# A change to a kernel

A Trainium2 kernel in raw Bass. Each change is traced through the code before it is run; then its result is given, and at the end why.

## The inputs

From the reference program:

~~~python
kernel_name = 'mk_gnn_ffn_d1_gnn_r32_45f451'
~~~

The reference program's inputs, by name, type and shape:

~~~text
x: float32 [3125, 256]
src: int32 [50000]
dst: int32 [50000]
edge_weight: float32 [50000]
L0_gnn_W1: float32 [256, 256]
L0_gnn_b1: float32 [256]
L0_gnn_W2: float32 [256, 256]
L0_gnn_b2: float32 [256]
L0_gnn_eps: float32 [1]
L0_gnn_offset: float32 [256]
L0_gnn_scale: float32 [256]
L0_ffn_Wr: float32 [256, 8]
L0_ffn_br: float32 [8]
L0_ffn_ln_g: float32 [8, 256]
L0_ffn_ln_b: float32 [8, 256]
L0_ffn_W1: float32 [8, 256, 1024]
L0_ffn_b1: float32 [8, 1024]
L0_ffn_W2: float32 [8, 1024, 256]
L0_ffn_b2: float32 [8, 256]
~~~

## The kernel

This version passes the check below. Parts that the changes do not touch are left out, as marked.

~~~python
from contextlib import ExitStack
import numpy as np
import concourse.bass as bass
from concourse import mybir
ALU = mybir.AluOpType
ACT = mybir.ActivationFunctionType
AX_X = mybir.AxisListType.X
F32 = mybir.dt.float32
F16 = mybir.dt.float16
BF16 = mybir.dt.bfloat16
I32 = mybir.dt.int32
U32 = mybir.dt.uint32
P = 128
def moe_gnn_program(nc, x, src, dst, edge_weight, gW1, gb1, gW2, gb2, geps, goffset, gscale,
                    Wr, br, ln_g, ln_b, W1, b1, W2, b2, sum_d):
    N, D = x.shape
    E = src.shape[0]
    NE, _, H = W1.shape
    KC, HC = D // P, H // P
    NT = (N + P - 1) // P
    LAST = N - (NT - 1) * P
    NB = NT
# ... lines 23 to 44 stand in the diff
    FT = (N * KTOP + NE * (P - 1)) // P
    XR = 4
    FT += -FT % XR
    WSCALE = 32.0
    WE = 2 * KC * H
    assert WE == 2 * HC * D
    PREP2 = 3
# ... lines 52 to 58 stand in the diff
        def sb(name, shape, dt):
            return ctx.enter_context(nc.sbuf_tensor(name, shape, dt))
        def sem(name):
            return ctx.enter_context(nc.semaphore(name))
        bank = [ctx.enter_context(nc.psum_tensor(f"bank{i}", [P, 512], F32)) for i in range(8)]
        Wall = sb("Wall", [P, 2 * NE * WE], F16)
        RA = sb("RA", [P, (NT + 1) * D], F32)
        RB = sb("RB", [P, NT * D], F32)
# ... lines 67 to 69 left out
        def f32view(t, at, n):
            return t[:, 2 * at:2 * (at + n)].bitcast(F32)
        def w2_part(e, a, part):
            pieces = Wall[:, W2BASE + e * WE + a * 2 * H:W2BASE + e * WE + (a + 1) * 2 * H]
# ... lines 74 to 81 stand in the diff
        at = w2f + PREP2 * WE // 2
# ... lines 83 to 88 left out
        at = 0
# ... lines 90 to 94 left out
        for k in range(3):
            spread_d.append(f32view(Wall, at, RG * NB)[0:NB, :].rearrange("p (t b) -> p t b", b=NB))
# ... lines 97 to 116 stand in the diff
        pos_i, pos_j = (f32view(Wall, at + k * P, P).bitcast(I32) for k in range(1, 3))
        at += 3 * P
        blk_h = f32view(Wall, at, (EC + 1) // 2).bitcast(F16)[:, 0:EC]
# ... lines 120 to 149 stand in the diff
        for q in range(2):
# ... lines 151 to 160 left out
        aggT, h1T, xT = ([rec_all[:, (2 * k + q) * D:(2 * k + q + 1) * D] for q in range(2)] for k in range(3))
# ... lines 162 to 168 stand in the diff
        iota_h = sb("iota_h", [P, 256], F16)
        tile_at = sb("tile_at", [P, NT], F32)
        part_i = sb("part_i", [P, 1], F32)
# ... lines 172 to 178 stand in the diff
        b1T = sb("b1T", [P, NE * HC], F32)
# ... lines 180 to 186 left out
        eps1 = sb("eps1", [P, 1], F32)
# ... lines 188 to 190 left out
        rstd = sb("rstd", [P, NT], F32)
        nmr = sb("nmr", [P, NT], F32)
# ... lines 193 to 199 stand in the diff
        at += 96
        room_i, room_f = small[:, at:at + 33].bitcast(I32), small[:, at + 34:at + 67]
# ... lines 202 to 208 stand in the diff
        rt = gbuf[:, :, :].rearrange("p a d -> p (a d)")
# ... lines 210 to 214 left out
        topv = rslice(3, 2 * NT).rearrange("p (k t) -> p k t", k=2)
# ... lines 216 to 221 stand in the diff
        r_posf = rslice(2, RC)
# ... lines 223 to 236 left out
        code_row = sem("code_row")
        steps_ready = sem("steps_ready")
        spread_built = sem("spread_built")
# ... lines 240 to 245 stand in the diff
        stats_done = sem("stats_done")
# ... lines 247 to 254 left out
        act_step = sem("act_step")
        pool_step = sem("pool_step")
        xl_scaled = sem("xl_scaled")
        xl_done = sem("xl_done")
        eps_ready = sem("eps_ready")
        acc_set = sem("acc_set")
        xl_stored = sem("xl_stored")
# ... lines 262 to 268 left out
        bias_mm = sem("bias_mm")
        payload_set = sem("payload_set")
        hot_built = sem("hot_built")
        words_built = sem("words_built")
        sort_built = sem("sort_built")
        sort_mm = sem("sort_mm")
        recs_taken = sem("recs_taken")
        gathered = [sem(f"gathered{j}") for j in range(RING)]
        sw_built = sem("sw_built")
        agg_mm = sem("agg_mm")
        agg_added = sem("agg_added")
# ... lines 280 to 285 left out
        t_out = sem("t_out")
# ... lines 287 to 320 left out
        block = ctx.enter_context(nc.Block())
        FULL = (NT - 1) * P
        STORES = 16 * 2 * (NT // G + 1)
        def groups(c):
            return (CH[c] + RG - 1) // RG
# ... lines 326 to 341 stand in the diff
        def _(sp):
# ... lines 343 to 345 left out
            for a, t in ((src, e_key), (dst, e_idx), (edge_weight, ew)):
                sp.dma_start(t[0:EREST, EFULL:EC], a[EFULL * P:E].rearrange("(p c) -> p c", c=1)).then_inc(edges_in, 16)
# ... lines 348 to 364 left out
            for g in range(NT // G):
# ... lines 366 to 374 stand in the diff
                    sp.dma_start(rows[N:N + P, h * P:(h + 1) * P], zrow).then_inc(spare_zeroed, 16)
            sp.wait_ge(xl_stored, 16 * (NT // G + 1))
            sp.wait_ge(acc_set, NT // G)
# ... lines 378 to 381 left out
            sp.dma_start(x1[:, 0:XEARLY, :], x[0:XEARLY * P, :].rearrange("(t p) d -> p t d", p=P)).then_inc(x_early, 16)
# ... lines 383 to 423 left out
        def _(pool):
            steps = [0]
            def link(ins):
                steps[0] += 1
                ins.then_inc(pool_step, 1)
                pool.wait_ge(pool_step, steps[0])
# ... lines 430 to 447 left out
            link(pool.affine_select(out=upto[:, :], in_=upto[:, :], compare_op=ALU.is_ge, fill=0.0, base=0,
# ... lines 449 to 477 stand in the diff
                pool.wait_ge(recs_taken, c + 1)
                for t in range(T0[c], T0[c] + CH[c]):
                    if t >= RING:
# ... lines 481 to 487 stand in the diff
            for g in range(NT // G):
# ... lines 489 to 491 left out
                rows = x1[:, G * g:G * (g + 1), :]
# ... lines 493 to 523 left out
        def _(pe):
# ... lines 525 to 537 left out
            def starts_of_blocks(c):
                pe.wait_ge(totals_ready, c + 1)
                mm(ranks[0:NB, 160:161], above[0:NB, 0:NB], incl[:, CH[c] - 1:CH[c]], start=True, stop=True).then_inc(block_starts, 1)
            def ends_of_pairs(c):
                pe.wait_ge(pairs_ready, c + 1)
# ... lines 543 to 549 stand in the diff
                w = len(cols) * NB
# ... lines 551 to 567 left out
                if 0 <= i - at["place"] < groups(c):
                    places(c, i - at["place"])
            def sort_step(c, k):
                n, s = T0[c] + k, (T0[c] + k) % SR
# ... lines 572 to 607 stand in the diff
                if j:
                    pe.wait_ge(w_done, j)
                for hc in range(HC // 2):
                    for kc in range(KC):
                        w = kc * H + (HC // 2 * a + hc) * P
# ... lines 613 to 639 stand in the diff
                        ln_b_product(CONV_AT[i + 1])
            pe.wait_ge(agg_added, STEPS)
# ... lines 642 to 762 left out
        def _(act):
            act.nop().then_inc(gelu_done, 4)
# ... lines 765 to 794 stand in the diff
                               scale=biasT[:, 64 + KC * e + a:65 + KC * e + a]).then_inc(w_hi, 1)
            def w2_high(e, a, load):
                act.wait_ge(staged, 16 * (load + 1))
# ... lines 798 to 808 stand in the diff
            for n in range(-2, NT + 2 * G + 3):
                t = n + 2
                if 0 <= t < NT:
# ... lines 812 to 818 stand in the diff
                    if t >= 2:
                        act.wait_ge(lg_mm, t - 1)
                    act.activation(xT[t % 2], bank[5 + t % 2][:, 0:D], ACT.Copy).then_inc(r_out, 1)
# ... lines 822 to 882 left out
        def _(dve):
            steps = [0]
            def link(ins):
                steps[0] += 1
                ins.then_inc(dve_step, 1)
                dve.wait_ge(dve_step, steps[0])
# ... lines 889 to 909 left out
            def bases(c):
# ... lines 911 to 922 left out
                link(dve.scalar_tensor_tensor(out=pairs_n, in0=last_n, scalar=1.0, in1=first_n, op0=ALU.add, op1=ALU.subtract))
# ... lines 924 to 948 stand in the diff
                n, w = sum(groups(j) for j in range(c)) + k, len(cols)
# ... lines 950 to 955 left out
            def take_places(c, k):
# ... lines 957 to 959 left out
                dve.tensor_reduce(pos_f[:, cols[0]:cols[-1] + 1], bank[4 + n % 2][:, 0:w * NB].rearrange("p (t b) -> p t b", b=NB),
                                  AX_X, ALU.max).then_inc(place_taken, 1)
            def lanes(c):
                C, c0 = CH[c], T0[c]
# ... lines 964 to 972 stand in the diff
                    column_hots(c, i)
# ... lines 974 to 981 left out
                if 0 <= i - at["spread"] < groups(c):
                    spread(c, i - at["spread"])
                if 0 <= i - at["take"] < groups(c):
# ... lines 985 to 1000 left out
            def coefficients(nth, lo, hi):
                dve.wait_ge(root_done, nth)
                refine(rstd[:, lo:hi], lnt[:, 2, lo:hi], lnt[:, 1, lo:hi])
                link(dve.scalar_tensor_tensor(out=nmr[:, lo:hi], in0=lnt[:, 0, lo:hi], scalar=-0.5, in1=rstd[:, lo:hi],
# ... lines 1005 to 1023 stand in the diff
                    spread(0, k)
                take_places(0, k)
            lanes(0)
            for h, (lo, hi) in enumerate(((0, 2 * G), (2 * G, NT))):
                for t in range(lo, hi):
                    if t % G == 0:
                        dve.wait_ge(x_group[t // G], 32 if t // G == NT // G - 1 else 16)
                    dve.bn_stats(stats[:, t, :], x_in[:, t, :]).then_inc(stats_done, 1)
                dve.wait_ge(stats_done, hi)
# ... lines 1033 to 1097 stand in the diff
                dve.scalar_tensor_tensor(out=Wall[:, e * WE + (KC + a) * H:e * WE + (KC + a + 1) * H],
# ... lines 1099 to 1103 left out
                dve.tensor_tensor(b1T[:, at:at + HC // 2], biasT[:, at:at + HC // 2],
                                  bank[7][:, 0:HC // 2], ALU.add).then_inc(w_done, 1)
            def w2_low(e, a, n):
                dve.wait_ge(w_hi, n + 1)
                dve.scalar_tensor_tensor(out=w2_part(e, a, 1), in0=w2_staged(a), scalar=WSCALE, in1=w2_part(e, a, 0),
                                         op0=ALU.mult, op1=ALU.subtract).then_inc(w_done, 1)
            def late(j):
                w2_low(LATE[j // 2], j % 2, len(CONV) + j)
# ... lines 1112 to 1118 stand in the diff
                    if c + 2 < NCH:
                        rank_part(c + 2, i - 2)
                    if c + 1 < NCH:
# ... lines 1122 to 1132 stand in the diff
                            w1_low(CONV_AT[i])
# ... lines 1134 to 1334 left out
~~~

## The check

Each version is built for the chip and then run in the instruction-level simulator with its race detector on. The run must end, and the outputs must be finite and agree with the reference within bounds. A version can fail by a data race, a semaphore race, a deadlock, NaN or inf, wrong values, a read of memory that it has not written, or a refusal by the build. The simulator fills memory that was never written with NaN and refuses most reads of bytes that still belong to an earlier tile.

## Change 1, to the kernel above

~~~diff
--- before.py
+++ after.py
@@ -23,22 +23,25 @@
     EC = (E + P - 1) // P
     EFULL = E // P
     EREST = E - EFULL * P
-    CH = (72, 96, 110, EC - 278)
+    CH = (79, 104, 104, EC - 287)
     NCH = len(CH)
     T0 = [sum(CH[:c]) for c in range(NCH)]
-    SN = [(C + NB - 1 + 1) // 2 * 2 for C in CH]
+    SN = [-(-(C + NB - 1) // 4) * 4 for C in CH]
     SB = [sum(SN[:c]) for c in range(NCH)]
     STEPS = sum(SN)
     CMAX = max(CH) + max(CH) % 2
-    assert CMAX <= P
+    assert max(SN) <= P
     RG = 20
     RING = 32
-    LEAD = 3
+    LEAD = 6
+    SWR = 8
+    LAG = 4
     SR = 8
-    BASE = NB + 1
-    KMID = NT // 2 + 1
-    KOFF = KMID * P
-    BIG = 32768.0
+    PACK = 4
+    KOFF = (NT // 2 + 1) * P
+    BIG = float(1 << 20)
+    SHIFT = 14
+    XSCALE = 1024.0
     KTOP = 2
     LN_EPS, GNN_EPS = 1e-5, 1e-10
     RC = KTOP * NT
@@ -52,7 +55,7 @@
     LATE = (4, 5, 6, 7, 3)
     G = 5
     assert NT % G == 0
-    xl_d = nc.dram_tensor("xl_d", (N, D), F32, kind="Internal").ap()
+    xl_d = nc.dram_tensor("xl_d", (N, 2 * D), F16, kind="Internal").ap()
     xn_d = nc.dram_tensor("xn_d", (N + P, D), F32, kind="Internal").ap()
     biasrow_d = nc.dram_tensor("biasrow_d", (3, (NE + 1) * D), BF16, kind="Internal").ap()
     with ExitStack() as ctx:
@@ -74,8 +77,8 @@
             return pieces.rearrange("p (c two d) -> p c two d", two=2, d=D)[:, :, part, :]
         w2f = W2BASE // 2
         x_in = f32view(Wall, w2f, NT * D).rearrange("p (t d) -> p t d", d=D)
-        xl = f32view(Wall, w2f + NT * D, NT * D).rearrange("p (t d) -> p t d", d=D)
-        ring = f32view(Wall, 2 * w2f - RING * D, RING * D)
+        x_parts = f32view(Wall, w2f + NT * D, NT * D).bitcast(F16).rearrange("p (t d) -> p t d", d=2 * D)
+        ring = f32view(Wall, 2 * w2f - RING * D, RING * D).bitcast(F16)
         acc = RA[:, :].rearrange("p (t d) -> p t d", d=D)
         h2, xn = acc, acc
         x1 = RB[:, :].rearrange("p (t d) -> p t d", d=D)
@@ -97,20 +100,14 @@
             at += RG * NB
         incl, base = (f32view(Wall, at + k * P, P)[0:NB, :] for k in range(2))
         at += 2 * P
-        PAY = 5
+        PAY = 4
         epay = f32view(Wall, at, EC * PAY).rearrange("p (c k) -> p c k", k=PAY)
         e16 = f32view(Wall, at, EC * PAY).bitcast(F16).rearrange("p (c k two) -> p c k two", k=PAY, two=2)
-        eb16 = f32view(Wall, at, EC * PAY).bitcast(BF16).rearrange("p (c k two) -> p c k two", k=PAY, two=2)
-        nwords, wwords = e16[:, :, 2, :], eb16[:, :, 3, :]
         at += EC * PAY
         lo_hot = f32view(Wall, at, SR * P // 2).bitcast(F16).rearrange("p (s n) -> p s n", s=SR)
         at += SR * P // 2
-        lo_node = f32view(Wall, at, SR * P).rearrange("p (s n) -> p s n", s=SR)
-        at += SR * P
-        lo_wt = f32view(Wall, at, SR * P).rearrange("p (s n) -> p s n", s=SR)
-        at += SR * P
-        lo_rest = f32view(Wall, at, SR * P // 2).bitcast(BF16).rearrange("p (s n) -> p s n", s=SR)
-        at += SR * P // 2
+        lo_word = f32view(Wall, at, SR * 2 * P).rearrange("p (s k n) -> p s k n", s=SR, k=2)
+        at += SR * 2 * P
         hi16 = f32view(Wall, at, SR * P // 2).bitcast(F16).rearrange("p (s n) -> p s n", s=SR)
         at += SR * P // 2
         pos_f = f32view(Wall, at, P)
@@ -120,30 +117,46 @@
         at += (EC + 1) // 2
         blk_i = f32view(Wall, at, EC).bitcast(I32)
         at += EC
-        k_up = f32view(Wall, at, EC)
+        off_zero = f32view(Wall, at, EC)
         at += EC
+        w_s = f32view(Wall, at, EC)
+        at += EC
+        idx_s, idx_t = (f32view(Wall, at + k * P, P) for k in range(2))
+        tile_hot = [f32view(Wall, at + k * P, P) for k in range(2, 4)]
+        at += 4 * P
         sel = f32view(Wall, at, P).bitcast(F16)[0:NB, :]
         at += P
         after = f32view(Wall, at, P).bitcast(F16)[0:NB, :]
         at += P
-        row25 = f32view(Wall, at, 256)[0:1, :]
-        at += 256
-        step_v = f32view(Wall, at, 256)[0:1, :]
-        at += 256
+        row_b, row_t = (f32view(Wall, at + k * P, P)[0:1, :] for k in range(2))
+        row_i = f32view(Wall, at + 2 * P, P)[0:1, :].bitcast(I32)
+        at += 3 * P
         small25 = f32view(Wall, at, 64)[0:NB, :]
         at += 64
         assert at <= w2f
-        rank_s, rank_e, first_n, last_n, pairs_n, some_n, ends_n, starts_n, delta_n, code_n, down_n = (
-            small25[:, k:k + 1] for k in range(11))
+        rank_s, first_n, last_n, pairs_n, some_n, ends_n, starts_n, delta_n, shift_n, down_n = (
+            small25[:, k:k + 1] for k in range(10))
         first_i, last_i = (small25[:, k:k + 1].bitcast(I32) for k in range(12, 14))
-        code_h = small25[:, 14:15].bitcast(F16)[:, 0:1]
+        down_h, delta_h = (small25[:, k:k + 1].bitcast(F16)[:, 0:1] for k in range(14, 16))
+        tile_col = f32view(Wall, at, 1)
+        w_max = f32view(Wall, at + 1, 2)
+        w_top = f32view(Wall, at + 3, 1)[0:1, :]
+        w_exp = f32view(Wall, at + 4, 2).bitcast(I32)
+        at += 8
+        assert at <= w2f
         rec_all = gbuf[:, :, :].rearrange("p a d -> p (a d)")
         rec_i = rec_all[:, 0:EC].bitcast(I32)
-        rec_f = rec_all[:, EC:3 * EC].rearrange("p (c k) -> p c k", k=2)
-        assert 3 * EC + STEPS // 2 <= 8 * D
-        step_tab = rec_all[0:1, 3 * EC:3 * EC + STEPS // 2].bitcast(I32)
-        iota_c = RB[:, NT * D - BASE * P // 2:NT * D].bitcast(F16)
-        XEARLY = (NT * D - BASE * P // 2) // D
+        rec_key, rec_w, rec_r = (rec_all[:, EC + k * STEPS:EC + (k + 1) * STEPS] for k in range(3))
+        at = EC + 3 * STEPS
+        at += at % 2
+        above_big = rec_all[:, at:at + P // 2].bitcast(BF16)
+        iota_k = rec_all[:, at + P // 2:at + P].bitcast(F16)
+        assert at + P <= 8 * D
+        SWF = SWR * 2 * P // 2
+        TABF = STEPS // PACK
+        XEARLY = (NT * D - SWF - 2 * TABF) // D
+        Sw = RB[:, NT * D - SWF:NT * D].bitcast(F16).rearrange("p (s k n) -> p s k n", s=SWR, k=2)
+        blk_tab, slot_tab = (RB[0:1, NT * D - SWF - k * TABF:NT * D - SWF - (k - 1) * TABF].bitcast(I32) for k in (1, 2))
         xs = [RA[:, q * D:(q + 1) * D] for q in range(XR)]
         at = XR * D
         xhi, xlo, hhi, hlo, h32, ysb = [], [], [], [], [], []
@@ -162,7 +175,6 @@
         ident = sb("ident", [P, P], F32)
         ones = sb("ones", [P, P], F32)
         above = sb("above", [P, P], F32)
-        above_big = sb("above_big", [P, P], F16)
         upto = sb("upto", [32, 32], F32)
         iota_i = RA[:, 0:256].bitcast(I32)
         iota_f = sb("iota_f", [P, P], F32)
@@ -172,7 +184,9 @@
         zero_h = sb("zero_h", [P, 256], F16)
         one_h = sb("one_h", [P, 1], F16)
         one_b = sb("one_b", [3, P], BF16)
-        Sw = sb("Sw", [P, 4, P], F32)
+        w_scale = sb("w_scale", [P, 1], F32)
+        w_back = sb("w_back", [P, 1], F32)
+        small = sb("small", [P, 4 * P], F32)
         exp_tab = sb("exp_tab", [1, FT // XR], I32)
         exp_row = sb("exp_row", [1, FT + XR + FT // XR], F32)
         biasT = sb("biasT", [P, P], F32)
@@ -193,7 +207,6 @@
         mean1 = sb("mean1", [P, NT], F32)
         warm = sb("warm", [P, 1], F32)
         ends = sb("ends", [P, 1], F32)
-        small = Sw[:, :, :].rearrange("p s n -> p (s n)")
         stats = small[:, 0:NT * 6].rearrange("p (t s) -> p t s", s=6)
         at = NT * 6
         cnt, cprev, first = (small[:, at + 32 * k:at + 32 * (k + 1)] for k in range(3))
@@ -202,7 +215,6 @@
         at += 68
         past = small[0:32, at:at + P].bitcast(F16)
         assert at + P <= 4 * P
-        gate = sb("gate", [P, 2, NT], F32)
         rows_in = stage[:, 0:P]
         e_key, e_idx = (stage[:, (k + 1) * 400:(k + 1) * 400 + EC].bitcast(I32) for k in range(2))
         ew = stage[:, 1200:1200 + EC]
@@ -216,6 +228,7 @@
         topi = rslice(4, 2 * NT).rearrange("p (k t) -> p k t", k=2)
         r_ok = rslice(5, NT)
         r_e = rslice(6, NT)
+        gate = rt[:, 900:900 + 2 * NT].rearrange("p (k t) -> p k t", k=2)
         r_oh = rt[:, 1400:1400 + NE * RC // 2].bitcast(F16)
         r_cum = rt[:, 1600:1600 + NE * RC // 2].bitcast(F16)
         r_pos = rt[:, 0:NE * RC]
@@ -240,6 +253,18 @@
         place_mm = sem("place_mm")
         place_taken = sem("place_taken")
         eps_in = sem("eps_in")
+        x_read = sem("x_read")
+        w_peak = sem("w_peak")
+        w_rows = sem("w_rows")
+        w_tops = sem("w_tops")
+        scale_ready = sem("scale_ready")
+        scale_mm = sem("scale_mm")
+        hi_rows = sem("hi_rows")
+        sw_hi = sem("sw_hi")
+        idx_out = sem("idx_out")
+        idx_turned = sem("idx_turned")
+        idx_back = sem("idx_back")
+        idx_mm = sem("idx_mm")
         x1_cleared = sem("x1_cleared")
         x_early = sem("x_early")
         x_late = sem("x_late")
@@ -326,16 +351,18 @@
         def group_cols(c, k):
             return range(k * RG, min((k + 1) * RG, CH[c]))
         def sort_tick(c, k):
-            return 1 + k * (CH[c] - 9) // CH[c + 1]
+            return 1 + k * (CH[c] - 14) // CH[c + 1]
+        def records_tick(c):
+            return sort_tick(c, CH[c + 1] - 1) + LAG + 2
         def rank_ticks(c):
             n = groups(c)
             return dict(total=n + 2, start=n + 4, base=n + 6, ends=n + 8, codes=n + 10, row=n + 12, table=n + 14,
-                        spread=n + 7, place=n + 9, take=n + 10, words=n + 15 if n < 4 else 2 * n + 11)
+                        spread=n + 11, place=n + 13, take=n + 14, words=2 * n + 15)
         CONV = [(e, k, a) for e in range(NE) for k in range(2 if e < PREP2 else 1) for a in range(2)]
         CONV_LOAD = {}
         for e, k, a in CONV:
             CONV_LOAD.setdefault((e, k), len(CONV_LOAD))
-        CONV_AT = {4 + 6 * j: j for j in range(len(CONV))}
+        CONV_AT = {4 + 11 * j // 2: j for j in range(len(CONV))}
         assert max(CONV_AT) < SN[-1]
         LATE_AT = {2 + 4 * j: j for j in range(2 * (len(LATE) - 1))}
         @block.sync
@@ -366,9 +393,9 @@
                 sp.wait_ge(xl_done, G * (g + 1))
                 full = G - 1 if g == NT // G - 1 else G
                 at = g * G * P
-                sp.dma_start(xl_d[at:at + full * P, :].rearrange("(t p) d -> p t d", p=P), xl[:, G * g:G * g + full, :]
+                sp.dma_start(xl_d[at:at + full * P, :].rearrange("(t p) d -> p t d", p=P), x_parts[:, G * g:G * g + full, :]
                              ).then_inc(xl_stored, 16)
-            sp.dma_start(xl_d[FULL:N, :], xl[0:LAST, NT - 1, :]).then_inc(xl_stored, 16)
+            sp.dma_start(xl_d[FULL:N, :], x_parts[0:LAST, NT - 1, :]).then_inc(xl_stored, 16)
             zrow = zero_h[:, :].bitcast(F32)
             for rows in (xn_d, sum_d):
                 for h in range(KC):
@@ -449,29 +476,27 @@
                                     pattern=[[1, 32]], channel_multiplier=-1))
             link(pool.tensor_scalar(above_big[:, :], ident[:, :], BIG, None, ALU.mult))
             link(pool.tensor_tensor(above_big[:, :], above_big[:, :], above[:, :], ALU.add))
+            link(pool.tensor_scalar(iota_k[:, :], iota_h[:, 0:P], float(P), None, ALU.add))
             link(pool.iota(iota_i[:, 0:1], [[1, 1]], base=0, channel_multiplier=1))
             link(pool.tensor_copy(part_i[:, :], iota_i[:, 0:1]))
             link(pool.tensor_scalar(down_n, part_i[0:NB, :], -1.0, float(NB), ALU.mult, ALU.add))
-            link(pool.tensor_copy(row25[:, 1:256], iota_h[0:1, 0:255]))
-            link(pool.tensor_scalar(row25[:, 1:256], row25[:, 1:256], float(BASE), float(NB), ALU.mult, ALU.add))
+            link(pool.tensor_copy(down_h, down_n))
             pool.memset(zero_h[:, :], 0.0)
             link(pool.memset(rows_in, 0.0))
             pool.nop().then_inc(const_done, 1)
-            ramp = RB[:, 0:KOFF].bitcast(I32)
-            link(pool.iota(ramp, [[1, KOFF]], base=-KOFF, channel_multiplier=0))
-            link(pool.tensor_copy(iota_c[:, 0:KOFF], ramp))
-            link(pool.iota(ramp, [[1, KOFF]], base=P, channel_multiplier=0))
-            link(pool.tensor_copy(iota_c[:, KOFF:BASE * P], ramp[:, 0:BASE * P - KOFF]))
             link(pool.iota(iota_i[:, 0:NT], [[1, NT]], base=0, channel_multiplier=0))
             pool.tensor_scalar(tile_at[:, :], iota_i[:, 0:NT], float(P), None, ALU.mult)
             pool.tensor_scalar(spare[:, :], part_i[:, :], float(N + 1), None, ALU.add)
             link(pool.memset(one_b[:, :], 1.0))
             pool.nop().then_inc(const_done, 1)
+            for t in range(NT):
+                pool.wait_ge(hi_rows, t + 1)
+                pool.tensor_tensor(x_parts[:, t, D:2 * D], x_in[:, t, :], x_parts[:, t, 0:D], ALU.subtract).then_inc(xl_done, 1)
             pool.wait_ge(eps_ready, 1)
             for g in range(NT // G):
-                pool.wait_ge(xl_done, G * (g + 1))
                 rows = slice(G * g, G * (g + 1))
-                pool.tensor_scalar(acc[:, rows, :], xl[:, rows, :], eps1[:, 0:1], None, ALU.mult).then_inc(acc_set, 1)
+                pool.tensor_tensor(acc[:, rows, :], x_in[:, rows, :],
+                                   eps1[:, 0:1].rearrange("p (a b) -> p a b", a=1).to_broadcast([P, G, D]), ALU.mult).then_inc(acc_set, 1)
             pool.wait_ge(acc_set, NT // G)
             pool.wait_ge(xl_stored, 16 * (NT // G + 1))
             for c in range(NCH):
@@ -481,7 +506,7 @@
                         of = max(k for k in range(NCH) if T0[k] <= t - RING)
                         pool.wait_ge(agg_mm, SB[of] + min(t - RING - T0[of] + NB - 1, SN[of] - 1) + 1)
                     pool.indirect_dma_start(
-                        out=ring[:, t % RING * D:(t % RING + 1) * D], out_offset=None, in_=xl_d,
+                        out=ring[:, t % RING * 2 * D:(t % RING + 1) * 2 * D], out_offset=None, in_=xl_d,
                         in_offset=bass.IndirectOffsetOnAxis(ap=rec_i[:, t:t + 1].bitcast(U32), axis=0),
                     ).then_inc(gathered[t % RING], 16)
             pool.wait_ge(mlp_in, 80)
@@ -543,7 +568,9 @@
                 mm(ranks[0:NB, 164:165], upto[0:NB, 0:NB], pairs_n, start=True, stop=True).then_inc(pair_ends, 1)
             def row_of_codes(c):
                 pe.wait_ge(codes_ready, c + 1)
-                mm(ranks[0:1, 192:192 + SN[c]], code_h, sel[:, 0:SN[c]], start=True, stop=True).then_inc(code_row, 1)
+                mm(ranks[0:1, 192:192 + SN[c]], down_h, sel[:, 0:SN[c]], start=True, stop=True)
+                mm(ranks[0:1, 320:320 + SN[c]], delta_h, sel[:, 0:SN[c]], start=True, stop=True)
+                mm(ranks[0:SN[c], 450:451], sel[:, 0:SN[c]], delta_h, start=True, stop=True).then_inc(code_row, 1)
             def places(c, k):
                 n = sum(groups(j) for j in range(c)) + k
                 cols = group_cols(c, k)
@@ -572,36 +599,43 @@
                 pe.wait_ge(sort_built, n + 1)
                 pe.wait_ge(words_built, n + 1)
                 if c and k == 0:
-                    pe.wait_ge(recs_taken, c)
+                    pe.wait_ge(idx_out, c)
                 if k == 0:
                     for j in range(PAY):
-                        mm(bank[j // 4][:, j % 4 * P:j % 4 * P + CH[c]], zero_h[:, 0:P], zero_h[:, 0:CH[c]],
+                        mm(bank[0][:, j * P:j * P + SN[c]], zero_h[:, 0:P], zero_h[:, 0:SN[c]],
                            start=True, stop=False, skip_group_check=True)
-                node = lo_node[:, s, :].bitcast(F16).rearrange("p (n two) -> p n two", two=2)
-                wt = lo_wt[:, s, :].bitcast(BF16).rearrange("p (n two) -> p n two", two=2)
-                for j, left in enumerate((node[:, :, 1], node[:, :, 0], wt[:, :, 1], wt[:, :, 0], lo_rest[:, s, :])):
-                    m = mm(bank[j // 4][:, j % 4 * P:j % 4 * P + CH[c]], left, hi16[:, s, 0:CH[c]],
+                for j in range(PAY):
+                    half = lo_word[:, s, j // 2, :].bitcast(F16).rearrange("p (n two) -> p n two", two=2)[:, :, 1 - j % 2]
+                    m = mm(bank[0][:, j * P:j * P + SN[c]], half, hi16[:, s, 0:SN[c]],
                            start=False, stop=k == CH[c] - 1, skip_group_check=True)
                 m.then_inc(sort_mm, 1)
+            def turn_indices(c):
+                pe.wait_ge(idx_out, c + 1)
+                nc.tensor.transpose(misc[0:SN[c], 0:P], idx_s[:, 0:SN[c]], ident[:, :]).then_inc(idx_turned, 1)
+            def indices_by_tile(c):
+                pe.wait_ge(idx_back, c + 1)
+                mm(misc[:, P:P + CH[c]], idx_t[0:SN[c], :], tile_hot[c % 2][0:SN[c], 0:CH[c]], start=True, stop=True).then_inc(idx_mm, 1)
             words = {}
             def ring_slot(c, i):
-                if i % 2 == 0:
-                    pe.wait_ge(steps_ready, c + 1)
-                    h = (SB[c] + i) // 2
-                    words[h] = pe.value_load(step_tab[0:1, h:h + 1], min_val=0, max_val=(BASE * CH[c]) ** 2 - 1)
-                word = words[(SB[c] + i) // 2]
-                tile = (word // BASE) % CH[c] if i % 2 == 0 else word // (BASE * CH[c] * BASE)
-                return (tile + T0[c]) % RING * D
+                h, k = divmod(SB[c] + i, PACK)
+                if k == 0:
+                    if i == 0:
+                        pe.wait_ge(steps_ready, c + 1)
+                    words[h] = pe.value_load(slot_tab[0:1, h:h + 1], min_val=0, max_val=RING ** PACK - 1)
+                return (words[h] // RING ** k) % RING * (2 * D)
             def agg_step(c, i):
                 n = SB[c] + i
                 at = pe.snap(ring_slot(c, i))
                 pe.wait_ge(sw_built, n + 1)
-                if n >= 2:
-                    pe.wait_ge(agg_added, n - 1)
+                if n >= 3:
+                    pe.wait_ge(agg_added, n - 2)
                 if i < CH[c]:
                     t = T0[c] + i
                     pe.wait_ge(gathered[t % RING], 16 * (t // RING + 1))
-                mm(bank[2 + n % 2][:, 0:D], Sw[:, n % 4, :], ring[:, bass.ds(at, D)], start=True, stop=True).then_inc(agg_mm, 1)
+                o = bank[1 + n % 3][:, 0:D]
+                mm(o, Sw[:, n % SWR, 0, :], ring[:, bass.ds(at, D)], start=True, stop=False)
+                mm(o, Sw[:, n % SWR, 1, :], ring[:, bass.ds(at, D)], start=False, stop=False)
+                mm(o, Sw[:, n % SWR, 0, :], ring[:, bass.ds(at + D, D)], start=False, stop=True).then_inc(agg_mm, 1)
             def ln_b_product(j):
                 e, k, a = CONV[j]
                 pe.wait_ge(staged, 16 * (CONV_LOAD[e, k] + 1))
@@ -613,27 +647,38 @@
                         m = mm(misc[:, hc:hc + 1], stage[:, w:w + P],
                                biasT[:, 80 + KC * e + kc:81 + KC * e + kc], start=kc == 0, stop=kc == KC - 1)
                 m.then_inc(b1_mm, 1)
-            at = rank_ticks(0)
             for k in range(groups(0)):
                 column_counts(0, k)
             starts_of_blocks(0)
+            pe.wait_ge(w_peak, 1)
+            mm(misc[0:1, 0:P], w_max[:, 0:1], ident[:, :], start=True, stop=True).then_inc(w_rows, 1)
             ends_of_pairs(0)
+            pe.wait_ge(w_tops, 1)
+            mm(misc[:, 200:201], ones[0:1, :], w_top, start=True, stop=True).then_inc(scale_mm, 1)
             row_of_codes(0)
             for k in range(groups(0)):
                 places(0, k)
             pe.wait_ge(small_in, 96)
+            pe.wait_ge(scale_ready, 1)
             nc.tensor.transpose(misc[:, 0:P], rows_in, ident[:, :]).then_inc(bias_mm, 1)
             for i in range(CH[0]):
                 sort_step(0, i)
                 rank_part(1, i)
+            pe.wait_ge(bias_mm, 2)
+            turn_indices(0)
+            indices_by_tile(0)
             for c in range(NCH):
                 k = 0
                 for i in range(SN[c]):
                     agg_step(c, i)
                     if c + 1 < NCH:
-                        while k < CH[c + 1] and sort_tick(c, k) <= i:
+                        while k < CH[c + 1] and sort_tick(c, k) + LAG <= i:
                             sort_step(c + 1, k)
                             k += 1
+                        if i == records_tick(c) + 1:
+                            turn_indices(c + 1)
+                        if i == records_tick(c) + 3:
+                            indices_by_tile(c + 1)
                     if c + 2 < NCH:
                         rank_part(c + 2, i - 2)
                     if c + 1 == NCH and i + 1 in CONV_AT and CONV[CONV_AT[i + 1]][1] == 0:
@@ -765,30 +810,44 @@
             def root(nth, lo, hi):
                 act.wait_ge(var_ready, nth)
                 act.activation(rstd[:, lo:hi], lnt[:, 2, lo:hi], ACT.Sqrt).then_inc(root_done, 1)
-            act.wait_ge(eps_in, 16)
-            act.activation(eps1[:, :], eps1[:, :], ACT.Copy, bias=1.0).then_inc(eps_ready, 1)
             root(1, 0, 2 * G)
             root(2, 2 * G, NT)
             for t in range(NT):
                 if t in (0, 2 * G):
                     act.wait_ge(xl_scaled, 1 if t == 0 else 2)
-                act.activation(xl[:, t, :], x_in[:, t, :], ACT.Identity, bias=nmr[:, t:t + 1], scale=rstd[:, t:t + 1]
-                               ).then_inc(xl_done, 1)
+                act.activation(x_parts[:, t, 0:D], x_in[:, t, :], ACT.Identity, bias=nmr[:, t:t + 1], scale=rstd[:, t:t + 1]
+                               ).then_inc(x_read, 1)
+                act.wait_ge(x_read, t + 1)
+                act.activation(x_in[:, t, :], x_in[:, t, :], ACT.Identity, bias=nmr[:, t:t + 1], scale=rstd[:, t:t + 1]
+                               ).then_inc(hi_rows, 1)
+            act.wait_ge(eps_in, 16)
+            act.wait_ge(scale_ready, 1)
+            act.activation(eps1[:, :], eps1[:, :], ACT.Copy, bias=1.0).then_inc(act_step, 1)
+            act.wait_ge(act_step, 1)
+            act.activation(eps1[:, :], eps1[:, :], ACT.Copy, scale=w_scale[:, 0:1]).then_inc(eps_ready, 1)
             def words(n):
                 s = n % SR
                 act.wait_ge(hot_built, n + 1)
-                last = act.activation(lo_node[:, s, :], lo_hot[:, s, :], ACT.Copy, scale=epay[:, n, 2:3])
-                if n >= CH[0] or n % 2 == 0:
-                    last = act.activation(lo_rest[:, s, :], lo_hot[:, s, :], ACT.Copy, scale=epay[:, n, 4:5])
-                last = act.activation(lo_wt[:, s, :], lo_hot[:, s, :], ACT.Copy, scale=epay[:, n, 3:4])
+                for k in range(2):
+                    last = act.activation(lo_word[:, s, k, :], lo_hot[:, s, :], ACT.Copy, scale=epay[:, n, 2 + k:3 + k])
                 last.then_inc(words_built, 1)
+            def sw_low(n):
+                act.wait_ge(sw_hi, n + 1)
+                act.activation(Sw[:, n % SWR, 1, :], Sw[:, n % SWR, 0, :], ACT.Copy, scale=rec_r[:, n:n + 1]).then_inc(sw_built, 1)
             for n in range(CH[0]):
                 words(n)
                 if n == 8:
                     act.wait_ge(bias_mm, 1)
                     act.activation(biasT[:, :], bank[7][:, 0:P], ACT.Copy).then_inc(bias_mm, 1)
-            for n in range(CH[0], EC):
-                words(n)
+            for n in range(LEAD):
+                sw_low(n)
+            for c in range(NCH - 1):
+                k = 0
+                for i in range(SN[c]):
+                    while k < CH[c + 1] and sort_tick(c, k) <= i:
+                        words(T0[c + 1] + k)
+                        k += 1
+                    sw_low(SB[c] + i + LEAD)
             def w1_high(e, a, load):
                 act.wait_ge(staged, 16 * (load + 1))
                 act.activation(Wall[:, e * WE + a * H:e * WE + (a + 1) * H], stage[:, a * H:(a + 1) * H], ACT.Copy,
@@ -798,11 +857,15 @@
                 act.activation(w2_part(e, a, 0), w2_staged(a), ACT.Copy, scale=WSCALE).then_inc(w_hi, 1)
             act.wait_ge(g_scaled, 1)
             act.wait_ge(recs_taken, NCH)
-            for e, k, a in CONV:
-                if k == 0:
-                    w1_high(e, a, CONV_LOAD[e, k])
-                else:
-                    w2_high(e, a, CONV_LOAD[e, k])
+            for i in range(SN[-1]):
+                if SB[-1] + i + LEAD < STEPS:
+                    sw_low(SB[-1] + i + LEAD)
+                if i in CONV_AT:
+                    e, k, a = CONV[CONV_AT[i]]
+                    if k == 0:
+                        w1_high(e, a, CONV_LOAD[e, k])
+                    else:
+                        w2_high(e, a, CONV_LOAD[e, k])
             def late(j):
                 w2_high(LATE[j // 2], j % 2, len(CONV_LOAD) + j // 2)
             act.wait_ge(agg_added, STEPS)
@@ -812,7 +875,7 @@
                     act.wait_ge(t_mm, t + 1)
                     if t >= 2:
                         act.wait_ge(h1_mm, t - 1)
-                    act.activation(aggT[t % 2], bank[t % 2][:, 0:D], ACT.Copy).then_inc(t_out, 1)
+                    act.activation(aggT[t % 2], bank[t % 2][:, 0:D], ACT.Copy, scale=w_back[:, 0:1]).then_inc(t_out, 1)
                 t = n - 2 * G - 3
                 if 0 <= t < NT:
                     act.wait_ge(r_mm, t + 1)
@@ -924,25 +987,39 @@
                 link(dve.tensor_tensor(pairs_n, pairs_n, some_n, ALU.mult))
                 dve.nop().then_inc(pairs_ready, 1)
             def codes(c):
-                S = SN[c]
+                C, S = CH[c], SN[c]
                 dve.wait_ge(pair_ends, c + 1)
                 link(dve.tensor_copy(ends_n, ranks[0:NB, 164:165]))
                 link(dve.tensor_tensor(starts_n, ends_n, pairs_n, ALU.subtract))
                 link(dve.tensor_tensor(delta_n, starts_n, first_n, ALU.subtract))
-                link(dve.scalar_tensor_tensor(out=code_n, in0=delta_n, scalar=float(BASE), in1=down_n, op0=ALU.mult, op1=ALU.add))
-                link(dve.tensor_copy(code_h, code_n))
+                link(dve.tensor_copy(delta_h, delta_n))
+                link(dve.tensor_scalar(shift_n, delta_n, float(1 << SHIFT), None, ALU.mult))
+                link(dve.tensor_scalar(base[:, 0:C], base[:, 0:C], shift_n, None, ALU.add))
                 link(dve.tensor_scalar(after[:, 0:S], iota_h[0:NB, 0:S], starts_n, None, ALU.is_ge))
                 link(dve.scalar_tensor_tensor(out=sel[:, 0:S], in0=iota_h[0:NB, 0:S], scalar=ends_n, in1=after[:, 0:S],
                                               op0=ALU.is_lt, op1=ALU.mult))
                 dve.nop().then_inc(codes_ready, 1)
+            def pack(row, table, radix):
+                four = row.rearrange("p (h k) -> p h k", k=PACK)
+                for k in range(PACK - 2, -1, -1):
+                    link(dve.scalar_tensor_tensor(out=table if k == 0 else four[:, :, k], in0=four[:, :, k + 1],
+                                                  scalar=float(radix), in1=four[:, :, k], op0=ALU.mult, op1=ALU.add))
             def step_table(c):
-                S = SN[c]
+                C, S = CH[c], SN[c]
+                h = slice(SB[c] // PACK, (SB[c] + S) // PACK)
                 dve.wait_ge(code_row, c + 1)
-                link(dve.tensor_tensor(step_v[:, 0:S], row25[:, 1:1 + S], ranks[0:1, 192:192 + S], ALU.subtract))
-                link(dve.tensor_scalar(step_v[:, 0:S], step_v[:, 0:S], float(NB + BASE * (CH[c] - 1)), None, ALU.min))
-                two = step_v[:, 0:S].rearrange("p (h k) -> p h k", k=2)
-                link(dve.scalar_tensor_tensor(out=step_tab[:, SB[c] // 2:(SB[c] + S) // 2], in0=two[:, :, 1],
-                                              scalar=float(BASE * CH[c]), in1=two[:, :, 0], op0=ALU.mult, op1=ALU.add))
+                link(dve.tensor_scalar(row_b[:, 0:S], ranks[0:1, 192:192 + S], -1.0, float(NB), ALU.mult, ALU.add))
+                link(dve.scalar_tensor_tensor(out=row_t[:, 0:S], in0=ranks[0:1, 320:320 + S], scalar=-1.0, in1=iota_h[0:1, 0:S],
+                                              op0=ALU.mult, op1=ALU.add))
+                link(dve.tensor_tensor(tile_col[0:S, :], part_i[0:S, :], ranks[0:S, 450:451], ALU.subtract))
+                link(dve.tensor_scalar(row_i[:, 0:S], row_t[:, 0:S], float(C - 1), float(T0[c]), ALU.min, ALU.add))
+                link(dve.tensor_scalar(row_i[:, 0:S], row_i[:, 0:S], RING - 1, None, ALU.bitwise_and))
+                link(dve.tensor_copy(row_t[:, 0:S], row_i[:, 0:S]))
+                pack(row_b[:, 0:S], blk_tab[:, h], 32)
+                pack(row_t[:, 0:S], slot_tab[:, h], RING)
+                if c >= 2:
+                    dve.wait_ge(idx_mm, c - 1)
+                link(dve.tensor_scalar(tile_hot[c % 2][0:S, 0:C], iota_f[0:S, 0:C], tile_col[0:S, :], None, ALU.is_equal))
                 dve.nop().then_inc(steps_ready, 1)
             def spread(c, k):
                 cols = group_cols(c, k)
@@ -964,9 +1041,10 @@
                 dve.wait_ge(place_taken, sum(groups(j) for j in range(c + 1)))
                 link(dve.tensor_scalar(pos_i[:, 0:C], pos_f[:, 0:C], -BIG, None, ALU.add))
                 link(dve.tensor_scalar(pos_j[:, 0:C], pos_i[:, 0:C], P - 1, None, ALU.bitwise_and))
-                link(dve.tensor_scalar(pos_i[:, 0:C], pos_i[:, 0:C], 7, None, ALU.arith_shift_right))
                 link(dve.tensor_copy(epay[:, c0:c0 + C, 0], pos_j[:, 0:C]))
-                link(dve.tensor_copy(epay[:, c0:c0 + C, 1], pos_i[:, 0:C]))
+                link(dve.tensor_scalar(pos_j[:, 0:C], pos_i[:, 0:C], 7, P - 1, ALU.arith_shift_right, ALU.bitwise_and))
+                link(dve.tensor_scalar(pos_i[:, 0:C], pos_i[:, 0:C], SHIFT, None, ALU.arith_shift_right))
+                link(dve.tensor_tensor(epay[:, c0:c0 + C, 1], pos_j[:, 0:C], pos_i[:, 0:C], ALU.add))
             def rank_part(c, i):
                 at = rank_ticks(c)
                 if 0 <= i < groups(c):
@@ -1005,19 +1083,36 @@
                                               op0=ALU.mult, op1=ALU.mult))
             for k in range(groups(0)):
                 column_hots(0, k)
-            link(dve.tensor_scalar(k_up, e_key, float(KOFF), float(P), ALU.is_ge, ALU.mult))
-            link(dve.scalar_tensor_tensor(out=nwords[:, :, 1], in0=e_key, scalar=-float(KOFF), in1=k_up, op0=ALU.add, op1=ALU.add))
-            link(dve.tensor_scalar(nwords[:, :, 0], e_idx, -float(KOFF), None, ALU.add))
+            dve.tensor_reduce(w_max[:, 0:1], ew, AX_X, ALU.max)
+            link(dve.tensor_reduce(w_max[:, 1:2], ew, AX_X, ALU.min))
+            link(dve.scalar_tensor_tensor(out=w_max[:, 0:1], in0=w_max[:, 1:2], scalar=-1.0, in1=w_max[:, 0:1],
+                                          op0=ALU.mult, op1=ALU.max))
+            dve.nop().then_inc(w_peak, 1)
+            link(dve.tensor_scalar(blk_i, e_key, P - 1, None, ALU.bitwise_and))
+            link(dve.tensor_scalar(e16[:, :, 2, 1], blk_i, float(P), None, ALU.add))
             totals(0)
-            link(dve.tensor_copy(wwords[:, :, 1], ew))
+            dve.wait_ge(w_rows, 1)
+            link(dve.tensor_reduce(w_top, bank[7][0:1, 0:P], AX_X, ALU.max))
+            link(dve.tensor_scalar(w_top, w_top, 1e-20, None, ALU.max))
+            dve.nop().then_inc(w_tops, 1)
+            link(dve.tensor_scalar(off_zero, e_idx, float(KOFF), float(P), ALU.is_ge, ALU.mult))
+            link(dve.scalar_tensor_tensor(out=e16[:, :, 3, 1], in0=e_idx, scalar=-float(KOFF), in1=off_zero, op0=ALU.add, op1=ALU.add))
             bases(0)
-            link(dve.tensor_tensor(ew, ew, wwords[:, :, 1], ALU.subtract))
+            dve.wait_ge(scale_mm, 1)
+            link(dve.tensor_copy(w_max[:, 0:1], bank[7][:, 200:201]))
+            link(dve.tensor_scalar(w_exp[:, 0:1], w_max[:, 0:1].bitcast(I32), 23, 255, ALU.arith_shift_right, ALU.bitwise_and))
+            link(dve.tensor_scalar(w_exp[:, 1:2], w_exp[:, 0:1], -1.0, 268.0, ALU.mult, ALU.add))
+            link(dve.tensor_scalar(w_scale[:, :].bitcast(I32), w_exp[:, 1:2], 23, None, ALU.logical_shift_left))
+            link(dve.tensor_scalar(w_exp[:, 0:1], w_exp[:, 0:1], -14.0 - 10.0, None, ALU.add))
+            link(dve.tensor_scalar(w_back[:, :].bitcast(I32), w_exp[:, 0:1], 23, None, ALU.logical_shift_left))
+            dve.nop().then_inc(scale_ready, 1)
+            link(dve.tensor_scalar(w_s, ew, w_scale[:, 0:1], None, ALU.mult))
+            link(dve.tensor_copy(e16[:, :, 2, 0], w_s))
+            codes(0)
+            link(dve.tensor_tensor(e16[:, :, 3, 0], w_s, e16[:, :, 2, 0], ALU.subtract))
+            dve.nop().then_inc(payload_set, 1)
             for k in range(min(groups(0), 3)):
                 spread(0, k)
-            link(dve.tensor_copy(wwords[:, :, 0], ew))
-            codes(0)
-            link(dve.tensor_tensor(epay[:, :, 4], ew, wwords[:, :, 0], ALU.subtract))
-            dve.nop().then_inc(payload_set, 1)
             step_table(0)
             for k in range(groups(0)):
                 if k >= 3:
@@ -1033,65 +1128,72 @@
                 moments(lo, hi)
                 link(dve.tensor_scalar(lnt[:, 2, lo:hi], lnt[:, 2, lo:hi], LN_EPS, None, ALU.add))
                 dve.nop().then_inc(var_ready, 1)
+            def scaled_coefficients(nth, lo, hi):
+                coefficients(nth, lo, hi)
+                link(dve.tensor_scalar(rstd[:, lo:hi], rstd[:, lo:hi], XSCALE, None, ALU.mult))
+                link(dve.tensor_scalar(nmr[:, lo:hi], nmr[:, lo:hi], XSCALE, None, ALU.mult))
+                dve.nop().then_inc(xl_scaled, 1)
             def sort_build(n):
                 s, c = n % SR, max(k for k in range(NCH) if T0[k] <= n)
                 if n >= SR:
                     dve.wait_ge(sort_mm, n - SR + 1)
-                lane, tile = epay[:, n, 0:1], epay[:, n, 1:2]
-                dve.tensor_scalar(lo_hot[:, s, :], iota_h[:, 0:P], lane, None, ALU.is_equal).then_inc(hot_built, 1)
-                if c == 0 and n % 2:
-                    dve.tensor_scalar(lo_rest[:, s, :], iota_h[:, 0:P], lane, epay[:, n, 4:5], ALU.is_equal, ALU.mult)
-                dve.tensor_scalar(hi16[:, s, 0:CH[c]], iota_h[:, 0:CH[c]], tile, None, ALU.is_equal).then_inc(sort_built, 1)
+                dve.tensor_scalar(lo_hot[:, s, :], iota_h[:, 0:P], epay[:, n, 0:1], None, ALU.is_equal).then_inc(hot_built, 1)
+                dve.tensor_scalar(hi16[:, s, 0:SN[c]], iota_h[:, 0:SN[c]], epay[:, n, 1:2], None, ALU.is_equal).then_inc(sort_built, 1)
             def records(c):
+                S, at = SN[c], slice(SB[c], SB[c] + SN[c])
+                dve.wait_ge(sort_mm, T0[c] + CH[c])
+                node, high, index, low = (bank[0][:, j * P:j * P + S] for j in range(PAY))
+                if c:
+                    dve.wait_ge(idx_turned, c)
+                dve.tensor_copy(idx_s[:, 0:S], index)
+                dve.tensor_copy(rec_w[:, at], high)
+                dve.tensor_copy(rec_key[:, at], node)
+                link(dve.tensor_copy(pos_f[:, 0:S], low))
+                dve.nop().then_inc(idx_out, 1)
+                link(dve.scalar_tensor_tensor(out=rec_r[:, at], in0=rec_w[:, at], scalar=0.0, in1=rec_w[:, at],
+                                              op0=ALU.is_equal, op1=ALU.add))
+                link(dve.reciprocal(rec_r[:, at], rec_r[:, at]))
+                link(dve.tensor_tensor(rec_r[:, at], rec_r[:, at], pos_f[:, 0:S], ALU.mult))
+            def indices_back(c):
+                dve.wait_ge(idx_turned, c + 1)
+                dve.wait_ge(steps_ready, c + 1)
+                link(dve.tensor_copy(idx_t[0:SN[c], :], bank[7][0:SN[c], 0:P]))
+                dve.nop().then_inc(idx_back, 1)
+            def indices(c):
                 C, c0 = CH[c], T0[c]
-                dve.wait_ge(sort_mm, c0 + C)
-                piece = [bank[j // 4][:, j % 4 * P:j % 4 * P + C] for j in range(PAY)]
-                dve.tensor_scalar(rec_i[:, c0:c0 + C], piece[1], float(KOFF), None, ALU.add)
-                dve.tensor_copy(rec_f[:, c0:c0 + C, 0], piece[0])
-                link(dve.tensor_copy(pos_f[:, 0:C], piece[4]))
-                link(dve.tensor_tensor(pos_f[:, 0:C], pos_f[:, 0:C], piece[3], ALU.add))
-                link(dve.tensor_tensor(rec_f[:, c0:c0 + C, 1], pos_f[:, 0:C], piece[2], ALU.add))
+                dve.wait_ge(idx_mm, c + 1)
+                link(dve.tensor_scalar(pos_f[:, 0:C], bank[7][:, P:P + C], 0.0, -float(P), ALU.is_gt, ALU.mult))
+                link(dve.scalar_tensor_tensor(out=rec_i[:, c0:c0 + C], in0=bank[7][:, P:P + C], scalar=float(KOFF), in1=pos_f[:, 0:C],
+                                              op0=ALU.add, op1=ALU.add))
                 dve.nop().then_inc(recs_taken, 1)
             for n in range(CH[0]):
                 if n == 1:
-                    coefficients(1, 0, 2 * G)
-                    dve.nop().then_inc(xl_scaled, 1)
+                    scaled_coefficients(1, 0, 2 * G)
                 if n == 3:
-                    coefficients(2, 2 * G, NT)
-                    dve.nop().then_inc(xl_scaled, 1)
+                    scaled_coefficients(2, 2 * G, NT)
                 rank_part(1, n)
                 sort_build(n)
             records(0)
+            indices_back(0)
+            indices(0)
             words = {}
-            def step_word(c, i):
-                h = (SB[c] + i) // 2
+            def block_of(n):
+                h, k = divmod(n, PACK)
                 if h not in words:
-                    words[h] = dve.value_load(step_tab[0:1, h:h + 1], min_val=0, max_val=(BASE * CH[c]) ** 2 - 1)
-                return words[h]
-            def block_of(c, i):
-                word = step_word(c, i)
-                return word % BASE if i % 2 == 0 else (word // (BASE * CH[c])) % BASE
-            def tile_of(c, i):
-                word = step_word(c, i)
-                return (word // BASE) % CH[c] if i % 2 == 0 else word // (BASE * CH[c] * BASE)
-            def chunk_of(n):
-                return max(k for k in range(NCH) if SB[k] <= n)
-            def sw_build(n):
-                c = chunk_of(n)
-                i = n - SB[c]
-                if n >= 4:
-                    dve.wait_ge(agg_mm, n - 3)
-                t = tile_of(c, i)
-                r = [rec_f[:, bass.ds(t + T0[c], 1), k] for k in range(2)]
-                dve.tensor_scalar(Sw[:, n % 4, :], iota_c[:, bass.ds(block_of(c, i) * P, P)], r[0], r[1],
-                                  ALU.is_equal, ALU.mult).then_inc(sw_built, 1)
+                    words[h] = dve.value_load(blk_tab[0:1, h:h + 1], min_val=0, max_val=32 ** PACK - 1)
+                return nc.s_assert_within((words[h] // 32 ** k) % 32, min_val=0, max_val=NT,
+                                          skip_runtime_bounds_check_because="a step's block is one of NT or the one after them")
+            def sw_high(n):
+                if n >= SWR:
+                    dve.wait_ge(agg_mm, n - SWR + 1)
+                dve.tensor_scalar(Sw[:, n % SWR, 0, :], iota_k[:, :], rec_key[:, n:n + 1], rec_w[:, n:n + 1],
+                                  ALU.is_equal, ALU.mult).then_inc(sw_hi, 1)
             def agg_add(n):
-                c = chunk_of(n)
                 dve.wait_ge(agg_mm, n + 1)
                 if n:
                     dve.wait_ge(agg_added, n)
-                a = RA[:, bass.ds(block_of(c, n - SB[c]) * D, D)]
-                dve.tensor_tensor(a, a, bank[2 + n % 2][:, 0:D], ALU.add).then_inc(agg_added, 1)
+                a = RA[:, bass.ds(block_of(n) * D, D)]
+                dve.tensor_tensor(a, a, bank[1 + n % 3][:, 0:D], ALU.add).then_inc(agg_added, 1)
             def w1_low(j):
                 e, _, a = CONV[j]
                 dve.wait_ge(w_hi, j + 1)
@@ -1112,7 +1214,7 @@
             dve.wait_ge(acc_set, NT // G)
             link(dve.memset(RA[:, NT * D:], 0.0))
             for n in range(LEAD):
-                sw_build(n)
+                sw_high(n)
             for c in range(NCH):
                 k = 0
                 for i in range(SN[c]):
@@ -1122,11 +1224,15 @@
                         while k < CH[c + 1] and sort_tick(c, k) <= i:
                             sort_build(T0[c + 1] + k)
                             k += 1
-                        if i == sort_tick(c, CH[c + 1] - 1) + 3:
+                        if i == records_tick(c):
                             records(c + 1)
+                        if i == records_tick(c) + 2:
+                            indices_back(c + 1)
+                        if i == records_tick(c) + 4:
+                            indices(c + 1)
+                    if SB[c] + i + LEAD < STEPS:
+                        sw_high(SB[c] + i + LEAD)
                     agg_add(SB[c] + i)
-                    if SB[c] + i + LEAD < STEPS:
-                        sw_build(SB[c] + i + LEAD)
                     if c + 1 == NCH and i in CONV_AT:
                         e, k2, a = CONV[CONV_AT[i]]
                         if k2 == 0:
~~~

### Trace

1. Diff by hunk.
 - Constants: CH, SN (multiples of 4), LEAD 6, SWR 8, LAG 4, PACK 4, BIG 2^20, SHIFT 14.
 - `xl_d` becomes fp16 [N, 2D]; `x_parts` replaces `xl`; `ring` becomes fp16.
 - Scratch: PAY 4, `lo_word`, `idx_s/idx_t`, `tile_hot`, row buffers. `rec_key/w/r`, `above_big`, `iota_k` go into gbuf; `Sw` and two tables go into the tail of RB; `small` gets its own tensor; `gate` moves to rt[900:].
 - Twelve semaphores are added; ticks and CONV_AT change.
 - Pool: x low halves, acc from `x_in`. PE: sort into bank 0, aggregation in banks 1-3 with three matmuls, index turn in bank 7.
 - ACT: two x passes, `sw_low`, conversions interleaved. DVE: weight scale, codes, tables, records, `sw_high`.

2. Sizes. NB is 25 by the old `BASE`/`row25` arithmetic if NT=25; `stage` spacing gives EC <= 400. The old assert needs 4+6*21=130 < SN[-1], so EC is above 384. EC=391 fits: CH=(79,104,104,104), SN=(104,128,128,128), STEPS=488. max(SN)=128 passes, and so does CONV_AT's last, 4+115=119 < 128. EC is printed as `(E + P - 1) // P`, which is 391 for the 50000 edges.

3. gbuf: 391+3*488=1855, padded to 1856, plus 128 gives 1984 <= 2048. RB: SWF=1024 and TABF=122, so the tables start at float 5132; XEARLY=20 ends at 5120. The early x load stays clear of them. In Wall the scratch is about 370 floats smaller than before: 250 saved on the two `e_oh` as CMAX falls, 512 saved on the words, 512 added for the indices, rows 384 against 512, and 8 more.

4. Does packing survive? `e16[...,2,1]` holds node+128 (128..255) as the high fp16 of a float, never a NaN pattern; the low half holds the scaled weight. Multiplying by a hot 1.0 keeps the bits, and hot 0 gives a signed zero. `1 - j % 2` picks node, high weight, index, low weight, which is the order `records` unpacks.

5. Bank 0 clearing: four `start=True` zero products each clear the whole bank's bits, as the Trainium skill's PSUM page states. Data of the earlier three regions stays 0 with bits clear, so the first accumulating product overwrites there; region 3 adds to 0. Columns reach 3*128+128=512. The sums are right. Reuse waits `idx_out >= c`, raised after the linked copy of the last piece.

6. Scale: top weight exponent e gives w_scale=2^(141-e), so weights are below 32768 and fit fp16. With XSCALE 2^10 the total is 2^(151-e); `w_back` bits are e-24, that is 2^(e-151). eps1 carries w_scale and `x_in` carries XSCALE, so acc matches the products.

7. Startup order. PE: starts_of_blocks, w_peak, w_rows, ends_of_pairs, w_tops, scale_mm, codes. DVE: w_peak, totals, waits w_rows, w_tops, bases, waits scale_mm, scale_ready, codes. Each wait has an earlier producer. PE does not write bank 7 again before `scale_ready`.

8. x split: ACT writes the high half, waits `x_read >= t+1`, rewrites `x_in` in place, raises `hi_rows`; Pool subtracts and raises `xl_done`. Can the store miss a half? `xl_done` follows `hi_rows`, which follows `x_read`. The DVE statistics precede var_ready. Pool's acc reads the same finished `x_in`.

9. Sort pipeline for c=0: tick = 1 + k*65//104. DVE builds k at its tick and waits for sort k-8, whose tick is exactly 5 earlier; PE issues that at tick-5+4, one iteration before. PE's `agg_step(i-1)` then needs only add i-4. For c=1 and c=2 the ratio is 90/104, a gap of 6 or 7. ACT at iteration i needs hots and `sw_hi` that DVE issues in iteration i before `agg_add(i)`. No cycle.

10. Records for c=0: last tick 65, records_tick 71, PE turn at 72, back at 73, product at 74, indices at 75; `sw_high` first enters chunk 1 at i=98. For c=1 and c=2: 96..100 against 122. `tile_hot` is double and step_table(2) waits `idx_mm >= 1`. `pos_f` is used by rank chunk c+2 only until about i=29.

11. Sw ring: sw_high(8) waits agg_mm >= 1, so step 0 has been read. ACT writes half 1 after `sw_hi`, which inherits that wait; PE waits `sw_built`, raised by ACT. Bank 1+n%3: step 3 waits agg_added >= 1. A middle step 200 uses bank 3 and waits 198, the add of 197, same bank. Last step 487 uses bank 2, waits 485.

12. Tables: 4 digits of radix 32 stay below 2^20, exact in fp32. A step without a pair gives block 25, the spare RA block, and tile C-1, already gathered. Its rec_key is 0, which iota_k (from 128) never equals; rec_r is (1/1)*0, finite. SB is a multiple of 4, so the PE wait at i=0 precedes each chunk's first table read.

13. Index turn: each edge sits in one step, so the tile product has one nonzero term; values are negative or >= P, and `is_gt` removes the P. An empty lane gives KOFF, a valid row. Ring reuse: tile t waits for step t-32+24, while step t needs tile t, a slack of 8.

14. ACT now waits `g_scaled` and `recs_taken` before the last chunk's later `sw_low`. Could that stall? DVE's w1_low(0) at i=4 already needed `g_scaled` before the change, with only steps through 4 available; `sw_low` through SB[3]+5 is issued before the wait. This closes. CONV j on PE waits w_done j, raised at least four iterations earlier by DVE.

15. Lanes: (v>>7)&127 + (v>>14) equals tile+delta for a hot edge; other blocks stay below about 407000 < BIG. A padded edge in no block would give tile+delta-64, which could hit a real step. The value written into padding is in omitted lines, so nothing is proved; a padding key inside a real block with weight 0 is harmless.

16. Sw now lies in RB, read by PE. The wait before the late x1 load and the clear is omitted, as are `rslice` and gate's readers. These remain open; nothing printed contradicts them.

17. Weighing: no printed line yields a certain fault. The riskiest new access is ACT's write of Sw[:, n%8, 1, :] beside PE reads, closed by `dve.wait_ge(agg_mm, n - SWR + 1)` through `sw_hi`. The unseen late load, gate and padding hold the remaining risk. The forecast is a pass.

Verdict before the run: it passes the check (chance of passing: 66 in 100).

### Result

The version failed with a data race.

~~~text
RaceCondition: Single-core race (core 0)
READ(Wall) without proper synchronization with prior op WRITE(Wall) that updates gathered14 to 64, but this READ only waited on gathered14 >= 48. The prior op is SDMA packets on SWDGE queue 0 (qPoolDynamic) engines 0,1,2,3,4,5,6,7,8,9,10,11,12,13,14,15 (#110 on engine 0).
Prior Instruction I-688 :  PL DMACopy out=[dt.float16@Wall_set+56320:[[65536, 128], [1, 512]]] in=[dt.float16@xl_d_set:[[512, 3125], [1, 512]], dt.uint32@gbuf_set+110:[[2048, 128], [1, 1]], R[Pool_last_index_686]] queue=qPoolDynamic mode=Copy oob_is_err=True cce_op=AluOpType.bypass single_packet=False ant_dge_precooked=False  update:S[gathered14]+=16
Current Instruction I-6564 :  PE Matmult out=[dt.float32@bank2_set:[[512, 128], [1, 256]]] in=[dt.float16@Wall_set:R[PE_tmp_6562][[65536, 128], [1, 256]], dt.float16@RB_set+12544:[[12800, 128], [1, 128]]] start_tensor_calc=True stop_tensor_calc=False tile_size=(128, 128) tile_position=(0, 0) 
~~~

## Trying a fix

The write is tile 110's gather: 110 = 3*32+14, so `gathered14` rises to 64. The read waited for 48, tile 78's count. Its operands give RB offset 12544, Sw slot 7, and `bank2`, which fit step 103, the last of chunk 0. With `CH[0]` = 79 and the working NB = 25, 103 steps hold every pair; the rounding of `SN` adds step 103. It has no pair, so `step_table` clamps it to tile C-1 = 78, ring slot 14. Pool's wait for tile 110 is min(78+24, 103)+1 = 103, leaving step 103 uncounted. The old even rounding padded no chunk whose last tile gets overwritten. Pool must wait for all SN steps before replacing a chunk's last tile. Moving `CH` would only hide this.

~~~diff
--- before.py
+++ after.py
@@ -505,5 +505,6 @@
                     if t >= RING:
                         of = max(k for k in range(NCH) if T0[k] <= t - RING)
-                        pool.wait_ge(agg_mm, SB[of] + min(t - RING - T0[of] + NB - 1, SN[of] - 1) + 1)
+                        old = t - RING - T0[of]
+                        pool.wait_ge(agg_mm, SB[of] + (SN[of] if old == CH[of] - 1 else old + NB))
                     pool.indirect_dma_start(
                         out=ring[:, t % RING * 2 * D:(t % RING + 1) * 2 * D], out_offset=None, in_=xl_d,
~~~

Tile 110 now waits for `agg_mm` 104, so its gather follows step 103's read. Tile 110 is first needed at step 104+31, so the later wait closes no cycle. Other tiles keep their counts: chunk 1's last tile already waited for 104+128, and chunk 3's is never replaced. No space or semaphore is added. The remaining risk is a later fault that this one hid, most likely the left-out wait before the late x1 load over Sw and the tables. Chance of passing: 77 in 100.

The patched version passed the check.

The run confirms that tile 110's longer wait closes the reported race, and no second fault shows in the simulator; the patched version was not run on a chip. The patch cures the fault. It changes no other gather's count and keeps the whole change; what it gives up is the overlap of that one gather with step 103. The forecast's concern about the late x1 load rested on left-out lines and did not materialise.

## Why change 1 failed

The rule comes from the code and the message: a ring slot may be refilled only after its last reader, and a pad step is a reader too. Having i >= CH[0], the pad step has no `gathered` wait of its own, so Pool's count is the only thing that can order it.

Before the change, the chunks whose last tile is replaced had 96, 120 and 134 steps, exactly C + 24, so the last tile's ordinary count covered its last reader.

On a chip (not run) nothing excludes the overlap, but at most 103 pairs exist, so Sw is zero at step 103 and block 25 is the spare. Finite old or new bytes give zero: outputs should be unharmed.

The trace in hindsight. Step 13 went wrong: "tile t waits for step t-32+24, while step t needs tile t, a slack of 8". It tested whether Pool could stall, not whether every reader of the old tile was finished, and it never put the last tile of a chunk into `min(t - RING - T0[of] + NB - 1, SN[of] - 1) + 1`. Step 12 had the other half, "tile C-1, already gathered", and assumed that gathered meant still held. Step 2 had the rounded SN[0]. Joining the three would have shown the uncounted reader.

The slack of 8 is also not general: tiles 79 to 109 are used at step t + 25 and wait only for step t - 8, a distance of 33. In the patched version tile 110 waits for step 103 and is used at step 135, a distance of 32. Step 17 then named the Sw ring as the riskiest access, where the waits do close, and passed over the gather ring. Its sentence "no printed line yields a certain fault" was false: the printed wait of tile 110 leaves out step 103.

To carry over. When a change rounds a step count up, find what the pad steps read after clamping, and check that some wait orders the reuse of that slot after those reads. Where that wait is a computed count, put the last tile of each chunk into the formula.
